# A change to a kernel

A Trainium2 kernel in raw Bass. Each change is traced through the code before it is run; then its result is given, and at the end why.

## The inputs

From the reference program:

~~~python
kernel_name = 'mk_cond_resid_d2_seqx_r2_cf0125'
_drawn_inputs = setup_inputs
def setup_inputs(seed: int=0):
    np.random.seed(seed)
    _w = jnp.asarray
    def _rec_inputs():
        import jax
        import jax.numpy as jnp
        _rk = jax.random.key(seed)
        x = -7.109e-05 + 0.9999 * jax.random.normal(jax.random.fold_in(_rk, 1), (128, 128, 1024), jnp.float32)
        _lenS = 128 - jax.random.randint(jax.random.fold_in(_rk, 7), (128,), 0, max(1, 128 // 4) + 1, jnp.int32)
        _lenS2 = 128 - jax.random.randint(jax.random.fold_in(_rk, 8), (128,), 0, max(1, 128 // 4) + 1, jnp.int32)
        itok_B_0_7 = jax.random.randint(jax.random.fold_in(_rk, 11), (128,), 0, 8, jnp.int32)
        itok_B_0_6 = jax.random.randint(jax.random.fold_in(_rk, 12), (128,), 0, 7, jnp.int32)
        return (x, itok_B_0_7, itok_B_0_6)
    x, itok_B_0_7, itok_B_0_6 = _rec_inputs()
    def _L0_cond_setup():
        import jax, jax.numpy as jnp
        import numpy as np
        B, C, D, T, N_SUBJECTS = (128, 128, 128, 1024, 8)
        key = jax.random.key(seed)
        kx, ks, kw = jax.random.split(key, 3)
        x = jax.random.normal(kx, (B, C, T), dtype=jnp.float32)
        subjects = jax.random.randint(ks, (B,), 0, N_SUBJECTS, dtype=jnp.int64)
        weights = jax.random.normal(kw, (N_SUBJECTS, C, D), dtype=jnp.float32) * (1.0 / C ** 0.5)
        return {'x': x, 'subjects': subjects, 'weights': weights}
    _L0_cond_all = _L0_cond_setup()
    _L0_cond_in = {k: v for k, v in _L0_cond_all.items() if k in ('weights',)}
    del _L0_cond_all
    def _L1_cond_setup():
        import jax, jax.numpy as jnp
        import numpy as np
        B, T, D_IN, D_OUT = (16, 1024, 1024, 1024)
        N_ADAPTERS, RANK = (8, 16)
        key = jax.random.key(seed)
        k_x, k_w, k_a, k_b, k_s, k_idx = jax.random.split(key, 6)
        x = jax.random.normal(k_x, (B, T, D_IN), dtype=jnp.float32)
        W = jax.random.normal(k_w, (D_OUT, D_IN), dtype=jnp.float32) * (1.0 / np.sqrt(D_IN))
        A = jax.random.normal(k_a, (N_ADAPTERS, RANK, D_IN), dtype=jnp.float32) * 0.02
        Bm = jax.random.normal(k_b, (N_ADAPTERS, D_OUT, RANK), dtype=jnp.float32) * 0.02
        scalings = jnp.ones((N_ADAPTERS,), dtype=jnp.float32)
        adapter_idx = jax.random.randint(k_idx, (B,), 0, N_ADAPTERS, dtype=jnp.int32)
        return {'x': x, 'W': W, 'A': A, 'Bm': Bm, 'scalings': scalings, 'adapter_idx': adapter_idx}
    _L1_cond_all = _L1_cond_setup()
    _L1_cond_in = {k: v for k, v in _L1_cond_all.items() if k in ('W', 'A', 'Bm', 'scalings')}
    del _L1_cond_all
    return {'x': x, 'itok_B_0_7': itok_B_0_7, 'itok_B_0_6': itok_B_0_6, 'L0_cond_weights': _L0_cond_in['weights'], 'L1_cond_W': _L1_cond_in['W'], 'L1_cond_A': _L1_cond_in['A'], 'L1_cond_Bm': _L1_cond_in['Bm'], 'L1_cond_scalings': _L1_cond_in['scalings']}
def setup_inputs(seed=0):
    import zlib
    import numpy as np
    out = dict(_drawn_inputs(seed))
    spreads = {'L1_cond_scalings': (1.0, 0.2)}
    factors = {}
    for name, (base, spread) in spreads.items():
        noise = np.random.default_rng([zlib.crc32(name.encode()), seed]).standard_normal(out[name].shape)
        drawn = base * np.exp(spread * noise) if base else spread * noise
        out[name] = jnp.asarray(drawn.astype(out[name].dtype))
    for name, factor in factors.items():
        out[name] = (out[name] * factor).astype(out[name].dtype)
    return out
~~~

## The kernel

This version passes the check below.

~~~python
from contextlib import ExitStack
import concourse.bass as bass
from concourse import mybir
P = 128
BANK = 512
UNROLL = 4
ALU = mybir.AluOpType
F32 = mybir.dt.float32
F32R = mybir.dt.float32r
I32 = mybir.dt.int32
def cond_resid_kernel(nc, x, subjects, adapters, w0, W, A, Bm, scalings, out):
    NB, C, T = x.shape
    NS, _, D = w0.shape
    O = W.shape[0]
    NA, RANK, _ = A.shape
    KT = T // P
    OT = O // P
    HALVES = O // BANK
    KPB = BANK // P
    TPU = BANK // (2 * C)
    UNITS = KT // TPU
    GROUPS = NB // UNROLL
    QUAD = 2 * RANK
    NQ = P // QUAD
    assert C == D == P and NA * RANK == P and QUAD == 32 and GROUPS >= 3
    with ExitStack() as ctx:
        def sb(name, shape, dt=F32, scope=ctx):
            return scope.enter_context(nc.sbuf_tensor(name, shape, dt))
        def psum(name, shape):
            return ctx.enter_context(nc.psum_tensor(name, shape, F32))
        def sem(name):
            return ctx.enter_context(nc.semaphore(name))
        m_hi = sb("m_hi", [P, KT, O], F32R)
        m_lo = sb("m_lo", [P, KT, O], F32R)
        atab = sb("atab", [P, NA, KT, QUAD], F32R)
        wtab = sb("wtab", [P, NS, 2, D], F32R)
        ident = sb("ident", [P, P])
        ids = sb("ids", [1, 2, NB], I32)
        scale = sb("scale", [P, 1])
        x_in = sb("x_in", [P, UNROLL, T])
        x_hi = sb("x_hi", [P, 2, T], F32R)
        x_lo = sb("x_lo", [P, 2, T], F32R)
        y = sb("y", [P, 2, KT, 2, C], F32R)
        w_now = sb("w_now", [P, 2, 2, D], F32R)
        a_now = sb("a_now", [P, 2, KT, NQ, QUAD], F32R)
        stack = sb("stack", [P, C], F32R)
        with ExitStack() as prep:
            w_raw = sb("w_raw", [P, KT, OT, P], F32, prep)
        b_tab = sb("b_tab", [P, NA, O], F32R)
        with ExitStack() as prep:
            bt_hi = sb("bt_hi", [P, O], F32R, prep)
            bt_lo = sb("bt_lo", [P, O], F32R, prep)
            sel_hi = sb("sel_hi", [P, NA, NQ, 2, RANK], F32R, prep)
            sel_lo = sb("sel_lo", [P, NA, NQ, 2, RANK], F32R, prep)
        z_out = sb("z_out", [P, UNROLL, O])
        with ExitStack() as prep:
            a_raw = sb("a_raw", [P, T], F32, prep)
            w0_raw = sb("w0_raw", [P, NS, D], F32, prep)
        b_now = sb("b_now", [P, 2, O], F32R)
        b_raw = sb("b_raw", [P, NA, OT, RANK])
        b_flat = sb("b_flat", [P, OT, NA, RANK])
        z_ps = psum("z_ps", [P, 2, HALVES, BANK])
        y_ps = psum("y_ps", [P, 2, TPU, 2, C])
        r_ps = psum("r_ps", [P, BANK])
        x_landed = [sem(f"x_landed{u}") for u in range(UNROLL)]
        w_landed = [sem(f"w_landed{k}") for k in range(KT)]
        small_landed = {n: sem(f"{n}_landed") for n in ("ids", "w0", "a", "b")}
        z_stored = [sem(f"z_stored{u}") for u in range(UNROLL)]
        ident_ready = sem("ident_ready")
        w0_biased = sem("w0_biased")
        wtab_hi = sem("wtab_hi")
        wtab_ready = sem("wtab_ready")
        at_turned = sem("at_turned")
        atab_hi = sem("atab_hi")
        atab_ready = sem("atab_ready")
        b_flat_ready = sem("b_flat_ready")
        bt_turned = sem("bt_turned")
        bt_scaled = sem("bt_scaled")
        bt_split = sem("bt_split")
        sel_zeroed = sem("sel_zeroed")
        sel_ready = sem("sel_ready")
        w_turned = sem("w_turned")
        m_biased = sem("m_biased")
        m_hi_ready = sem("m_hi_ready")
        m_ready = sem("m_ready")
        b_spread = sem("b_spread")
        btab_ready = [sem(f"btab_ready{h}") for h in range(HALVES)]
        x_hi_ready = sem("x_hi_ready")
        x_lo_ready = sem("x_lo_ready")
        w_staged = sem("w_staged")
        a_staged = sem("a_staged")
        b_staged = sem("b_staged")
        y_done = sem("y_done")
        y_hi_ready = sem("y_hi_ready")
        y_left = sem("y_left")
        y_lo_ready = sem("y_lo_ready")
        r_done = sem("r_done")
        r_hi_ready = sem("r_hi_ready")
        r_left = sem("r_left")
        stack_ready = sem("stack_ready")
        z_done = sem("z_done")
        z_copied = [sem(f"z_copied{h}") for h in range(HALVES)]
        MBANKS = KT * HALVES
        RING = 2 * HALVES
        def m_bank(n):
            return z_ps[:, (n % RING) // HALVES, n % HALVES, :]
        def y_bank(n):
            return y_ps[:, n, :, :, :].rearrange("p j h c -> p (j h) c")
        block = ctx.enter_context(nc.Block())
        @block.sync
        def _(sp):
            sp.dma_start(w0_raw[:, :, :], w0.rearrange("s c d -> c s d")).then_inc(small_landed["w0"], 16)
            sp.dma_start(x_in[:, 0, :], x[0]).then_inc(x_landed[0], 16)
            sp.dma_start(a_raw[:, :], A.rearrange("a r t -> (a r) t")).then_inc(small_landed["a"], 16)
            for k in range(KT):
                sp.dma_start(w_raw[:, k, :, :],
                             W[:, k * P:(k + 1) * P].rearrange("(n o) t -> o n t", o=P)).then_inc(w_landed[k], 16)
            for b in range(1, UNROLL):
                sp.dma_start(x_in[:, b, :], x[b]).then_inc(x_landed[b], 16)
            def step(g, u, last):
                if not last:
                    sp.wait_ge(x_hi_ready, UNROLL * g + u + 1)
                    sp.wait_ge(x_lo_ready, UNROLL * g + u + 1)
                    sp.dma_start(x_in[:, u, :], x[bass.ds(UNROLL * g + (UNROLL + u), 1), :, :].rearrange("b c t -> (b c) t"))\
                      .then_inc(x_landed[u], 16)
                for h in range(HALVES):
                    sp.wait_ge(z_copied[h], UNROLL * g + u + 1)
                sp.dma_start(out[bass.ds(UNROLL * g + u, 1), :, :].rearrange("b c t -> (b c) t"), z_out[:, u, :])\
                  .then_inc(z_stored[u], 16)
            with sp.Fori(0, GROUPS - 1) as g:
                for u in range(UNROLL):
                    step(g, u, False)
            for u in range(UNROLL):
                step(GROUPS - 1, u, True)
            for u in range(UNROLL):
                sp.wait_ge(z_stored[u], 16 * GROUPS)
        @block.gpsimd
        def _(pool):
            pool.dma_start(ids[0:1, 0, :], subjects.rearrange("(a b) -> a b", a=1)).then_inc(small_landed["ids"], 16)
            pool.dma_start(ids[0:1, 1, :], adapters.rearrange("(a b) -> a b", a=1)).then_inc(small_landed["ids"], 16)
            nc.gpsimd.memset(ident[:, :], 0.0).then_inc(ident_ready, 1)
            pool.wait_ge(ident_ready, 1)
            nc.gpsimd.affine_select(out=ident[:, :], in_=ident[:, :], compare_op=ALU.not_equal, fill=1.0,
                                    base=0, pattern=[[-1, P]], channel_multiplier=1).then_inc(ident_ready, 1)
            nc.gpsimd.memset(sel_hi[:, :, :, :, :].bitcast(F32), 0.0).then_inc(sel_zeroed, 1)
            nc.gpsimd.memset(sel_lo[:, :, :, :, :].bitcast(F32), 0.0).then_inc(sel_zeroed, 1)
            pool.wait_ge(ident_ready, 2)
            pool.wait_ge(sel_zeroed, 2)
            for q in range(NQ):
                sel = sel_hi if q % 2 == 0 else sel_lo
                for half in range(2):
                    nc.gpsimd.tensor_copy(sel[:, :, q, half, :],
                                          ident[:, :].rearrange("p (a r) -> p a r", r=RANK)).then_inc(sel_ready, 1)
            pool.wait_ge(small_landed["b"], 16 * (NA + 1))
            nc.gpsimd.tensor_copy(b_flat[:, :, :, :], b_raw[:, :, :, :].rearrange("p a n r -> p n a r"))\
              .then_inc(b_flat_ready, 1)
            pool.wait_ge(small_landed["ids"], 32)
            def stage(g, u, first):
                slot = u % 2
                again = not (first and u < 2)
                s = pool.value_load(ids[0:1, 0, bass.ds(UNROLL * g + u, 1)], min_val=0, max_val=NS - 1)
                a = pool.value_load(ids[0:1, 1, bass.ds(UNROLL * g + u, 1)], min_val=0, max_val=NA - 1)
                if first and u == 0:
                    pool.wait_ge(wtab_ready, 1)
                if again:
                    pool.wait_ge(y_done, UNITS * (UNROLL * g + u - 1))
                nc.gpsimd.tensor_copy(w_now[:, slot, :, :], wtab[:, bass.ds(s, 1), :, :].rearrange("p s h d -> p (s h) d"))\
                  .then_inc(w_staged, 1)
                if first and u == 0:
                    for h in range(HALVES):
                        pool.wait_ge(btab_ready[h], NA)
                if again:
                    pool.wait_ge(z_done, HALVES * (UNROLL * g + u - 1))
                nc.gpsimd.tensor_copy(b_now[:, slot, :], b_tab[:, bass.ds(a, 1), :].rearrange("p a o -> p (a o)"))\
                  .then_inc(b_staged, 1)
            for u in range(UNROLL):
                stage(0, u, True)
            with pool.Fori(1, GROUPS) as g:
                for u in range(UNROLL):
                    stage(g, u, False)
        @block.scalar
        def _(act):
            act.dma_start(b_raw[:, :, :, :].rearrange("p a n r -> p a (n r)"),
                          Bm.rearrange("a (p n) r -> p a (n r)", n=OT)).then_inc(small_landed["b"], 16)
            for a in range(NA):
                act.dma_start(scale[a * RANK:(a + 1) * RANK, :],
                              scalings[a:a + 1].rearrange("(a b) -> a b", a=1).to_broadcast([RANK, 1]))\
                   .then_inc(small_landed["b"], 16)
            act.wait_ge(w0_biased, 1)
            nc.scalar.copy(wtab[:, :, 0, :], w0_raw[:, :, :]).then_inc(wtab_hi, 1)
            act.wait_ge(x_landed[0], 16)
            nc.scalar.copy(x_hi[:, 0, :], x_in[:, 0, :]).then_inc(x_hi_ready, 1)
            for n in range(KT // KPB):
                act.wait_ge(at_turned, n + 1)
                nc.scalar.copy(atab[:, :, n * KPB:(n + 1) * KPB, 0:RANK].rearrange("p a k r -> p k a r"),
                               y_bank(n).rearrange("p k (a r) -> p k a r", r=RANK)).then_inc(atab_hi, 1)
            for n in range(MBANKS):
                k, h = n // HALVES, n % HALVES
                if k // KPB == h:
                    act.wait_ge(m_biased, k + 1)
                else:
                    act.wait_ge(w_turned, n + 1)
                nc.scalar.copy(m_hi[:, k, h * BANK:(h + 1) * BANK], m_bank(n)).then_inc(m_hi_ready, 1)
            for n in range(0, NA * HALVES, 2):
                act.wait_ge(b_spread, n + 1)
                a, h = n // HALVES, n % HALVES
                nc.scalar.copy(b_tab[:, a, h * BANK:(h + 1) * BANK], m_bank(n)).then_inc(btab_ready[h], 1)
            def split_x(g, u, first):
                act.wait_ge(x_landed[u], 16 * g + 16)
                if not (first and u < 2):
                    act.wait_ge(y_done, UNITS * (UNROLL * g + u - 1))
                nc.scalar.copy(x_hi[:, u % 2, :], x_in[:, u, :]).then_inc(x_hi_ready, 1)
            def stage_a(g, u, first):
                a = act.value_load(ids[0:1, 1, bass.ds(UNROLL * g + u, 1)], min_val=0, max_val=NA - 1)
                if not (first and u < 2):
                    act.wait_ge(r_done, UNROLL * g + u - 1)
                parts = atab[:, bass.ds(a, 1), :, :].rearrange("p a k r -> p (a k) r")
                nc.scalar.copy(a_now[:, u % 2, :, :, :], parts.unsqueeze(2).to_broadcast([P, KT, NQ, QUAD]))\
                  .then_inc(a_staged, 1)
            def split_y(g, u, n, first):
                if n == 0 and not (first and u < 2):
                    act.wait_ge(z_done, HALVES * (UNROLL * g + u - 1))
                act.wait_ge(y_done, UNITS * (UNROLL * g + u) + n + 1)
                tiles = slice(n * TPU, (n + 1) * TPU)
                nc.scalar.copy(y[:, u % 2, tiles, 0, :], y_ps[:, n % 2, :, 0, :]).then_inc(y_hi_ready, 1)
            def split_r(g, u, first):
                act.wait_ge(r_done, UNROLL * g + u + 1)
                if not (first and u == 0):
                    act.wait_ge(z_done, HALVES * (UNROLL * g + u))
                nc.scalar.copy(stack[:, :], r_ps[:, 0:C]).then_inc(r_hi_ready, 1)
            def copy_z(g, u, first):
                act.wait_ge(z_done, HALVES * (UNROLL * g + u) + 1)
                if not first:
                    act.wait_ge(z_stored[u], 16 * g)
                nc.scalar.copy(z_out[:, u, 0:BANK], z_ps[:, u % 2, 0, :]).then_inc(z_copied[0], 1)
            act.wait_ge(small_landed["ids"], 32)
            act.wait_ge(atab_ready, KT // KPB)
            stage_a(0, 0, True)
            split_x(0, 1, True)
            for n in range(UNITS):
                split_y(0, 0, n, True)
            def step(g, u, first, last):
                g1, u1, first1 = g + (u + 1) // UNROLL, (u + 1) % UNROLL, first and u + 1 < UNROLL
                g2, u2 = g + (u + 2) // UNROLL, (u + 2) % UNROLL
                next1, next2 = not (last and u == UNROLL - 1), not (last and u >= UNROLL - 2)
                split_r(g, u, first)
                if next1:
                    split_y(g1, u1, 0, first1)
                if next2:
                    split_x(g2, u2, False)
                if next1:
                    split_y(g1, u1, 1, first1)
                    stage_a(g1, u1, first1)
                copy_z(g, u, first)
                if next1:
                    split_y(g1, u1, 2, first1)
                    split_y(g1, u1, 3, first1)
            for u in range(UNROLL):
                step(0, u, True, False)
            with act.Fori(1, GROUPS - 1) as g:
                for u in range(UNROLL):
                    step(g, u, False, False)
            for u in range(UNROLL):
                step(GROUPS - 1, u, False, True)
        @block.vector
        def _(dve):
            dve.wait_ge(small_landed["w0"], 16)
            dve.wait_ge(ident_ready, 2)
            nc.vector.tensor_tensor(w0_raw[:, :, :], w0_raw[:, :, :],
                                    ident[:, :].unsqueeze(1).to_broadcast([P, NS, D]), ALU.add).then_inc(w0_biased, 1)
            dve.wait_ge(wtab_hi, 1)
            nc.vector.tensor_tensor(wtab[:, :, 1, :], w0_raw[:, :, :], wtab[:, :, 0, :], ALU.subtract)\
              .then_inc(wtab_ready, 1)
            dve.wait_ge(x_hi_ready, 1)
            nc.vector.tensor_tensor(x_lo[:, 0, :], x_in[:, 0, :], x_hi[:, 0, :], ALU.subtract).then_inc(x_lo_ready, 1)
            for n in range(KT // KPB):
                dve.wait_ge(atab_hi, n + 1)
                tiles = slice(n * KPB, (n + 1) * KPB)
                nc.vector.tensor_tensor(atab[:, :, tiles, RANK:QUAD].rearrange("p a k r -> p k a r"),
                                        y_bank(n).rearrange("p k (a r) -> p k a r", r=RANK),
                                        atab[:, :, tiles, 0:RANK].rearrange("p a k r -> p k a r"), ALU.subtract)\
                  .then_inc(atab_ready, 1)
            dve.wait_ge(small_landed["b"], 16 * (NA + 1))
            for n in range(HALVES):
                dve.wait_ge(bt_turned, n + 1)
                bank = y_bank(n)
                hi, lo = [t[:, :].rearrange("p (c k) -> p k c", k=OT)[:, n * KPB:(n + 1) * KPB, :] for t in (bt_hi, bt_lo)]
                nc.vector.tensor_scalar(bank, bank, scale[:, 0:1], None, ALU.mult).then_inc(bt_scaled, 1)
                dve.wait_ge(bt_scaled, n + 1)
                nc.vector.tensor_copy(hi, bank).then_inc(bt_split, 1)
                dve.wait_ge(bt_split, 2 * n + 1)
                nc.vector.tensor_tensor(lo, bank, hi, ALU.subtract).then_inc(bt_split, 1)
            def bias_m(n):
                k, h = n // HALVES, n % HALVES
                if k // KPB == h:
                    dve.wait_ge(w_turned, n + 1)
                    tile = m_bank(n)[:, (k % KPB) * P:(k % KPB + 1) * P]
                    nc.vector.tensor_tensor(tile, tile, ident[:, :], ALU.add).then_inc(m_biased, 1)
            bias_m(0)
            for n in range(MBANKS):
                if n + 1 < MBANKS:
                    bias_m(n + 1)
                k, h = n // HALVES, n % HALVES
                cols = slice(h * BANK, (h + 1) * BANK)
                dve.wait_ge(m_hi_ready, n + 1)
                nc.vector.tensor_tensor(m_lo[:, k, cols], m_bank(n), m_hi[:, k, cols], ALU.subtract).then_inc(m_ready, 1)
            for n in range(1, NA * HALVES, 2):
                dve.wait_ge(b_spread, n + 1)
                a, h = n // HALVES, n % HALVES
                nc.vector.tensor_copy(b_tab[:, a, h * BANK:(h + 1) * BANK], m_bank(n)).then_inc(btab_ready[h], 1)
            def split_x(g, u):
                dve.wait_ge(x_hi_ready, UNROLL * g + u + 1)
                nc.vector.tensor_tensor(x_lo[:, u % 2, :], x_in[:, u, :], x_hi[:, u % 2, :], ALU.subtract)\
                  .then_inc(x_lo_ready, 1)
            def split_y(g, u, n):
                unit = UNITS * (UNROLL * g + u) + n
                tiles = slice(n * TPU, (n + 1) * TPU)
                hi, lo = y[:, u % 2, tiles, 0, :], y[:, u % 2, tiles, 1, :]
                dve.wait_ge(y_hi_ready, unit + 1)
                nc.vector.tensor_tensor(lo, y_ps[:, n % 2, :, 0, :], hi, ALU.subtract).then_inc(y_left, 1)
                dve.wait_ge(y_left, unit + 1)
                nc.vector.tensor_tensor(lo, y_ps[:, n % 2, :, 1, :], lo, ALU.add).then_inc(y_lo_ready, 1)
            def split_r(g, u):
                lo = stack[P // 2:P, :]
                dve.wait_ge(r_hi_ready, UNROLL * g + u + 1)
                nc.vector.tensor_tensor(lo, r_ps[P // 2:P, 0:C], lo, ALU.subtract).then_inc(r_left, 1)
                dve.wait_ge(r_left, UNROLL * g + u + 1)
                nc.vector.tensor_tensor(lo, r_ps[P // 2:P, C:2 * C], lo, ALU.add).then_inc(stack_ready, 1)
            def copy_z(g, u, first):
                dve.wait_ge(z_done, HALVES * (UNROLL * g + u) + 2)
                if not first:
                    dve.wait_ge(z_stored[u], 16 * g)
                nc.vector.tensor_copy(z_out[:, u, BANK:2 * BANK], z_ps[:, u % 2, 1, :]).then_inc(z_copied[1], 1)
            split_x(0, 1)
            for n in range(UNITS):
                split_y(0, 0, n)
            def step(g, u, first, last):
                g1, u1 = g + (u + 1) // UNROLL, (u + 1) % UNROLL
                g2, u2 = g + (u + 2) // UNROLL, (u + 2) % UNROLL
                next1, next2 = not (last and u == UNROLL - 1), not (last and u >= UNROLL - 2)
                split_r(g, u)
                for n in range(UNITS if next1 else 0):
                    split_y(g1, u1, n)
                    if n == 0 and next2:
                        split_x(g2, u2)
                copy_z(g, u, first)
            for u in range(UNROLL):
                step(0, u, True, False)
            with dve.Fori(1, GROUPS - 1) as g:
                for u in range(UNROLL):
                    step(g, u, False, False)
            for u in range(UNROLL):
                step(GROUPS - 1, u, False, True)
        @block.tensor
        def _(pe):
            mm = nc.tensor.matmul
            pe.wait_ge(small_landed["a"], 16)
            pe.wait_ge(ident_ready, 2)
            for k in range(KT):
                turned = nc.tensor.transpose(y_bank(k // KPB)[:, k % KPB, :], a_raw[:, k * P:(k + 1) * P], ident[:, :])
                if k % KPB == KPB - 1:
                    turned.then_inc(at_turned, 1)
            pe.wait_ge(b_flat_ready, 1)
            for n in range(OT):
                if n % KPB == 0:
                    pe.wait_ge(atab_ready, n // KPB + 1)
                turned = nc.tensor.transpose(y_bank(n // KPB)[:, n % KPB, :],
                                             b_flat[:, n, :, :].rearrange("p a r -> p (a r)"), ident[:, :])
                if n % KPB == KPB - 1:
                    turned.then_inc(bt_turned, 1)
            for n in range(MBANKS):
                k, h = n // HALVES, n % HALVES
                if h == 0:
                    pe.wait_ge(w_landed[k], 16)
                if n >= RING:
                    pe.wait_ge(m_ready, n - RING + 1)
                for j in range(KPB):
                    turned = nc.tensor.transpose(m_bank(n)[:, j * P:(j + 1) * P], w_raw[:, k, h * KPB + j, :], ident[:, :])
                turned.then_inc(w_turned, 1)
            def first_layer(g, u, n, first):
                slot = u % 2
                if n == 0:
                    pe.wait_ge(w_staged, UNROLL * g + u + 1)
                    pe.wait_ge(x_lo_ready, UNROLL * g + u + 1)
                if not (first and u == 0 and n < 2):
                    pe.wait_ge(y_lo_ready, UNITS * (UNROLL * g + u) + n - 1)
                both = w_now[:, slot, :, :].rearrange("p h d -> p (h d)")
                for j in range(TPU):
                    k = n * TPU + j
                    cols = slice(k * P, (k + 1) * P)
                    yt = y_ps[:, n % 2, j, :, :].rearrange("p h c -> p (h c)")
                    mm(yt, x_hi[:, slot, cols], both, start=True, stop=False)
                    done = mm(yt, x_lo[:, slot, cols], both, start=False, stop=True)
                done.then_inc(y_done, 1)
            def rank_part(g, u, first):
                slot = u % 2
                pe.wait_ge(a_staged, UNROLL * g + u + 1)
                pe.wait_ge(y_lo_ready, UNITS * (UNROLL * g + u) + UNITS)
                if not (first and u == 0):
                    pe.wait_ge(stack_ready, UNROLL * g + u)
                for k in range(KT):
                    done = mm(r_ps[:, 0:2 * C], a_now[:, slot, k, :, :].rearrange("p q r -> p (q r)"),
                              y[:, slot, k, :, :].rearrange("p h c -> p (h c)"), start=(k == 0), stop=(k == KT - 1))
                done.then_inc(r_done, 1)
            def second_layer(g, u, h, ks, first):
                slot = u % 2
                if 0 in ks and not (first and u < 2):
                    pe.wait_ge(z_copied[h], UNROLL * g + u - 1)
                cols = slice(h * BANK, (h + 1) * BANK)
                z = z_ps[:, slot, h, :]
                for k in ks:
                    mm(z, y[:, slot, k, 0, :], m_hi[:, k, cols], start=(k == 0), stop=False)
                    mm(z, y[:, slot, k, 0, :], m_lo[:, k, cols], start=False, stop=False)
                    mm(z, y[:, slot, k, 1, :], m_hi[:, k, cols], start=False, stop=False)
            def add_rank_part(g, u, h):
                if h == 0:
                    pe.wait_ge(stack_ready, UNROLL * g + u + 1)
                    pe.wait_ge(b_staged, UNROLL * g + u + 1)
                mm(z_ps[:, u % 2, h, :], stack[:, :], b_now[:, u % 2, h * BANK:(h + 1) * BANK], start=False, stop=True)\
                    .then_inc(z_done, 1)
            pe.wait_ge(m_ready, MBANKS)
            pe.wait_ge(bt_split, 2 * HALVES)
            pe.wait_ge(sel_ready, 2 * NQ)
            for n in range(NA * HALVES):
                a, h = n // HALVES, n % HALVES
                cols = slice(h * BANK, (h + 1) * BANK)
                if n >= RING:
                    pe.wait_ge(btab_ready[h], (n - RING) // HALVES + 1)
                mm(m_bank(n), sel_hi[:, a, :, :, :].rearrange("p q h r -> p (q h r)"), bt_hi[:, cols], start=True, stop=False)
                mm(m_bank(n), sel_lo[:, a, :, :, :].rearrange("p q h r -> p (q h r)"), bt_lo[:, cols], start=False, stop=True)\
                    .then_inc(b_spread, 1)
            for h in range(HALVES):
                pe.wait_ge(btab_ready[h], NA)
            for n in range(UNITS):
                first_layer(0, 0, n, True)
            def step(g, u, first, last):
                g1, u1, first1 = g + (u + 1) // UNROLL, (u + 1) % UNROLL, first and u + 1 < UNROLL
                rank_part(g, u, first)
                for n in range(UNITS):
                    if not (last and u == UNROLL - 1):
                        first_layer(g1, u1, n, first1)
                    h, part = n * HALVES // UNITS, n % (UNITS // HALVES)
                    tiles = KT * HALVES // UNITS
                    second_layer(g, u, h, range(part * tiles, (part + 1) * tiles), first)
                    if (part + 1) * tiles == KT:
                        add_rank_part(g, u, h)
            for u in range(UNROLL):
                step(0, u, True, False)
            with pe.Fori(1, GROUPS - 1) as g:
                for u in range(UNROLL):
                    step(g, u, False, False)
            for u in range(UNROLL):
                step(GROUPS - 1, u, False, True)
INPUTS = ["x", "itok_B_0_7", "itok_B_0_6", "L0_cond_weights", "L1_cond_W", "L1_cond_A", "L1_cond_Bm",
          "L1_cond_scalings"]
def kernel(**inputs):
    import numpy as np
    import concourse.bacc as bacc
    from concourse.bass_utils import run_bass_kernel_spmd
    nc = bacc.Bacc("TRN2", target_bir_lowering=False, num_devices=1)
    arrays, args = {}, []
    for name in INPUTS:
        a = np.ascontiguousarray(inputs[name])
        arrays[f"in_{name}"] = a
        args.append(nc.dram_tensor(f"in_{name}", a.shape, mybir.dt.from_np(a.dtype), kind="ExternalInput").ap())
    shape = inputs["x"].shape
    args.append(nc.dram_tensor("out_0", shape, F32, kind="ExternalOutput").ap())
    cond_resid_kernel(nc, *args)
    r = run_bass_kernel_spmd(nc, [arrays], core_ids=[0])
    return r.results[0]["out_0"]
~~~

## The check

Each version is built for the chip and then run in the instruction-level simulator with its race detector on. The run must end, and the outputs must be finite and agree with the reference within bounds. A version can fail by a data race, a semaphore race, a deadlock, NaN or inf, wrong values, a read of memory that it has not written, or a refusal by the build. The simulator fills memory that was never written with NaN and refuses most reads of bytes that still belong to an earlier tile. The race detector takes semaphore waits and drains, with what follows from them, as order. Queue order serves between TensorE's matmuls and transposes, except in the row-tile case below; on another engine it does not order a compute instruction's write after an earlier compute instruction's read, whatever the distance. It also counts as data races, when nothing orders them, two engines on one PSUM bank and 32-partition quadrant, reads included; two matmuls from different row tiles of one tiling mode into one bank and quadrant; and two Pool instructions in which different Q7 cores both read or both write the same 16 partitions, the cores being counted from each operand's start partition. A wait on an engine's compute instruction covers its earlier compute instructions. Most reads of SBUF or PSUM bytes last written under another tensor's name are refused, padding included.

## Change 1, to the kernel above

~~~diff
--- before.py
+++ after.py
@@ -22,7 +22,7 @@
     GROUPS = NB // UNROLL
     QUAD = 2 * RANK
     NQ = P // QUAD
-    assert C == D == P and NA * RANK == P and QUAD == 32 and GROUPS >= 3
+    assert C == D == P and UNITS == 4 and HALVES == 2 and NA * RANK == P and QUAD == 32 and GROUPS >= 3
     with ExitStack() as ctx:
         def sb(name, shape, dt=F32, scope=ctx):
             return scope.enter_context(nc.sbuf_tensor(name, shape, dt))
@@ -64,7 +64,7 @@
         r_ps = psum("r_ps", [P, BANK])
         x_landed = [sem(f"x_landed{u}") for u in range(UNROLL)]
         w_landed = [sem(f"w_landed{k}") for k in range(KT)]
-        small_landed = {n: sem(f"{n}_landed") for n in ("ids", "w0", "a", "b")}
+        small_landed = {n: sem(f"{n}_landed") for n in ("ids", "w0", "a", "b", "scale")}
         z_stored = [sem(f"z_stored{u}") for u in range(UNROLL)]
         ident_ready = sem("ident_ready")
         w0_biased = sem("w0_biased")
@@ -104,17 +104,24 @@
         RING = 2 * HALVES
         def m_bank(n):
             return z_ps[:, (n % RING) // HALVES, n % HALVES, :]
-        def y_bank(n):
+        def a_bank(n):
             return y_ps[:, n, :, :, :].rearrange("p j h c -> p (j h) c")
+        def b_bank(n):
+            return z_ps[:, 1, n, :].rearrange("p (k c) -> p k c", c=P)
+        def spread_bank(n):
+            return z_ps[:, 1, n % HALVES, :]
         block = ctx.enter_context(nc.Block())
         @block.sync
         def _(sp):
-            sp.dma_start(w0_raw[:, :, :], w0.rearrange("s c d -> c s d")).then_inc(small_landed["w0"], 16)
-            sp.dma_start(x_in[:, 0, :], x[0]).then_inc(x_landed[0], 16)
-            sp.dma_start(a_raw[:, :], A.rearrange("a r t -> (a r) t")).then_inc(small_landed["a"], 16)
             for k in range(KT):
                 sp.dma_start(w_raw[:, k, :, :],
                              W[:, k * P:(k + 1) * P].rearrange("(n o) t -> o n t", o=P)).then_inc(w_landed[k], 16)
+                if k == KT // 2:
+                    sp.dma_start(w0_raw[:, :, :], w0.rearrange("s c d -> c s d")).then_inc(small_landed["w0"], 16)
+            sp.dma_start(x_in[:, 0, :], x[0]).then_inc(x_landed[0], 16)
+            sp.dma_start(a_raw[:, :], A.rearrange("a r t -> (a r) t")).then_inc(small_landed["a"], 16)
+            sp.dma_start(b_raw[:, :, :, :].rearrange("p a n r -> p a (n r)"),
+                         Bm.rearrange("a (p n) r -> p a (n r)", n=OT)).then_inc(small_landed["b"], 16)
             for b in range(1, UNROLL):
                 sp.dma_start(x_in[:, b, :], x[b]).then_inc(x_landed[b], 16)
             def step(g, u, last):
@@ -151,49 +158,50 @@
                 for half in range(2):
                     nc.gpsimd.tensor_copy(sel[:, :, q, half, :],
                                           ident[:, :].rearrange("p (a r) -> p a r", r=RANK)).then_inc(sel_ready, 1)
-            pool.wait_ge(small_landed["b"], 16 * (NA + 1))
-            nc.gpsimd.tensor_copy(b_flat[:, :, :, :], b_raw[:, :, :, :].rearrange("p a n r -> p n a r"))\
-              .then_inc(b_flat_ready, 1)
+            pool.wait_ge(small_landed["w0"], 16)
+            nc.gpsimd.tensor_tensor(w0_raw[:, :, :], w0_raw[:, :, :],
+                                    ident[:, :].unsqueeze(1).to_broadcast([P, NS, D]), ALU.add).then_inc(w0_biased, 1)
+            pool.wait_ge(wtab_hi, 1)
+            nc.gpsimd.tensor_tensor(wtab[:, :, 1, :], w0_raw[:, :, :], wtab[:, :, 0, :], ALU.subtract)\
+              .then_inc(wtab_ready, 1)
             pool.wait_ge(small_landed["ids"], 32)
-            def stage(g, u, first):
-                slot = u % 2
-                again = not (first and u < 2)
+            def stage_w(g, u, first):
                 s = pool.value_load(ids[0:1, 0, bass.ds(UNROLL * g + u, 1)], min_val=0, max_val=NS - 1)
+                if not (first and u < 2):
+                    pool.wait_ge(y_done, UNITS * (UNROLL * g + u - 1))
+                nc.gpsimd.tensor_copy(w_now[:, u % 2, :, :], wtab[:, bass.ds(s, 1), :, :].rearrange("p s h d -> p (s h) d"))\
+                  .then_inc(w_staged, 1)
+            def stage_b(g, u, first):
                 a = pool.value_load(ids[0:1, 1, bass.ds(UNROLL * g + u, 1)], min_val=0, max_val=NA - 1)
-                if first and u == 0:
-                    pool.wait_ge(wtab_ready, 1)
-                if again:
-                    pool.wait_ge(y_done, UNITS * (UNROLL * g + u - 1))
-                nc.gpsimd.tensor_copy(w_now[:, slot, :, :], wtab[:, bass.ds(s, 1), :, :].rearrange("p s h d -> p (s h) d"))\
-                  .then_inc(w_staged, 1)
                 if first and u == 0:
                     for h in range(HALVES):
                         pool.wait_ge(btab_ready[h], NA)
-                if again:
+                if not (first and u < 2):
                     pool.wait_ge(z_done, HALVES * (UNROLL * g + u - 1))
-                nc.gpsimd.tensor_copy(b_now[:, slot, :], b_tab[:, bass.ds(a, 1), :].rearrange("p a o -> p (a o)"))\
+                nc.gpsimd.tensor_copy(b_now[:, u % 2, :], b_tab[:, bass.ds(a, 1), :].rearrange("p a o -> p (a o)"))\
                   .then_inc(b_staged, 1)
-            for u in range(UNROLL):
-                stage(0, u, True)
-            with pool.Fori(1, GROUPS) as g:
+            def step(g, u, first, last):
+                if not (last and u == UNROLL - 1):
+                    stage_w(g + (u + 1) // UNROLL, (u + 1) % UNROLL, first and u + 1 < UNROLL)
+                stage_b(g, u, first)
+            pool.wait_ge(wtab_ready, 1)
+            stage_w(0, 0, True)
+            pool.wait_ge(small_landed["b"], 16)
+            nc.gpsimd.tensor_copy(b_flat[:, :, :, :], b_raw[:, :, :, :].rearrange("p a n r -> p n a r"))\
+              .then_inc(b_flat_ready, 1)
+            for u in range(UNROLL):
+                step(0, u, True, False)
+            with pool.Fori(1, GROUPS - 1) as g:
                 for u in range(UNROLL):
-                    stage(g, u, False)
+                    step(g, u, False, False)
+            for u in range(UNROLL):
+                step(GROUPS - 1, u, False, True)
         @block.scalar
         def _(act):
-            act.dma_start(b_raw[:, :, :, :].rearrange("p a n r -> p a (n r)"),
-                          Bm.rearrange("a (p n) r -> p a (n r)", n=OT)).then_inc(small_landed["b"], 16)
             for a in range(NA):
                 act.dma_start(scale[a * RANK:(a + 1) * RANK, :],
                               scalings[a:a + 1].rearrange("(a b) -> a b", a=1).to_broadcast([RANK, 1]))\
-                   .then_inc(small_landed["b"], 16)
-            act.wait_ge(w0_biased, 1)
-            nc.scalar.copy(wtab[:, :, 0, :], w0_raw[:, :, :]).then_inc(wtab_hi, 1)
-            act.wait_ge(x_landed[0], 16)
-            nc.scalar.copy(x_hi[:, 0, :], x_in[:, 0, :]).then_inc(x_hi_ready, 1)
-            for n in range(KT // KPB):
-                act.wait_ge(at_turned, n + 1)
-                nc.scalar.copy(atab[:, :, n * KPB:(n + 1) * KPB, 0:RANK].rearrange("p a k r -> p k a r"),
-                               y_bank(n).rearrange("p k (a r) -> p k a r", r=RANK)).then_inc(atab_hi, 1)
+                   .then_inc(small_landed["scale"], 16)
             for n in range(MBANKS):
                 k, h = n // HALVES, n % HALVES
                 if k // KPB == h:
@@ -201,10 +209,15 @@
                 else:
                     act.wait_ge(w_turned, n + 1)
                 nc.scalar.copy(m_hi[:, k, h * BANK:(h + 1) * BANK], m_bank(n)).then_inc(m_hi_ready, 1)
-            for n in range(0, NA * HALVES, 2):
-                act.wait_ge(b_spread, n + 1)
-                a, h = n // HALVES, n % HALVES
-                nc.scalar.copy(b_tab[:, a, h * BANK:(h + 1) * BANK], m_bank(n)).then_inc(btab_ready[h], 1)
+                if n == MBANKS * 3 // 4:
+                    act.wait_ge(w0_biased, 1)
+                    nc.scalar.copy(wtab[:, :, 0, :], w0_raw[:, :, :]).then_inc(wtab_hi, 1)
+            act.wait_ge(x_landed[0], 16)
+            nc.scalar.copy(x_hi[:, 0, :], x_in[:, 0, :]).then_inc(x_hi_ready, 1)
+            for n in range(KT // KPB):
+                act.wait_ge(at_turned, n + 1)
+                nc.scalar.copy(atab[:, :, n * KPB:(n + 1) * KPB, 0:RANK].rearrange("p a k r -> p k a r"),
+                               a_bank(n).rearrange("p k (a r) -> p k a r", r=RANK)).then_inc(atab_hi, 1)
             def split_x(g, u, first):
                 act.wait_ge(x_landed[u], 16 * g + 16)
                 if not (first and u < 2):
@@ -233,12 +246,16 @@
                 if not first:
                     act.wait_ge(z_stored[u], 16 * g)
                 nc.scalar.copy(z_out[:, u, 0:BANK], z_ps[:, u % 2, 0, :]).then_inc(z_copied[0], 1)
+            def fill_b_tab():
+                for n in range(0, NA * HALVES, HALVES):
+                    act.wait_ge(b_spread, n + 1)
+                    nc.scalar.copy(b_tab[:, n // HALVES, 0:BANK], spread_bank(n)).then_inc(btab_ready[0], 1)
+            for n in range(UNITS):
+                split_y(0, 0, n, True)
             act.wait_ge(small_landed["ids"], 32)
             act.wait_ge(atab_ready, KT // KPB)
             stage_a(0, 0, True)
             split_x(0, 1, True)
-            for n in range(UNITS):
-                split_y(0, 0, n, True)
             def step(g, u, first, last):
                 g1, u1, first1 = g + (u + 1) // UNROLL, (u + 1) % UNROLL, first and u + 1 < UNROLL
                 g2, u2 = g + (u + 2) // UNROLL, (u + 2) % UNROLL
@@ -246,15 +263,20 @@
                 split_r(g, u, first)
                 if next1:
                     split_y(g1, u1, 0, first1)
+                if first and u == 0:
+                    fill_b_tab()
                 if next2:
                     split_x(g2, u2, False)
                 if next1:
                     split_y(g1, u1, 1, first1)
                     stage_a(g1, u1, first1)
-                copy_z(g, u, first)
+                if not (first and u == 0):
+                    copy_z(g, u, first)
                 if next1:
                     split_y(g1, u1, 2, first1)
                     split_y(g1, u1, 3, first1)
+                if first and u == 0:
+                    copy_z(g, u, first)
             for u in range(UNROLL):
                 step(0, u, True, False)
             with act.Fori(1, GROUPS - 1) as g:
@@ -264,32 +286,6 @@
                 step(GROUPS - 1, u, False, True)
         @block.vector
         def _(dve):
-            dve.wait_ge(small_landed["w0"], 16)
-            dve.wait_ge(ident_ready, 2)
-            nc.vector.tensor_tensor(w0_raw[:, :, :], w0_raw[:, :, :],
-                                    ident[:, :].unsqueeze(1).to_broadcast([P, NS, D]), ALU.add).then_inc(w0_biased, 1)
-            dve.wait_ge(wtab_hi, 1)
-            nc.vector.tensor_tensor(wtab[:, :, 1, :], w0_raw[:, :, :], wtab[:, :, 0, :], ALU.subtract)\
-              .then_inc(wtab_ready, 1)
-            dve.wait_ge(x_hi_ready, 1)
-            nc.vector.tensor_tensor(x_lo[:, 0, :], x_in[:, 0, :], x_hi[:, 0, :], ALU.subtract).then_inc(x_lo_ready, 1)
-            for n in range(KT // KPB):
-                dve.wait_ge(atab_hi, n + 1)
-                tiles = slice(n * KPB, (n + 1) * KPB)
-                nc.vector.tensor_tensor(atab[:, :, tiles, RANK:QUAD].rearrange("p a k r -> p k a r"),
-                                        y_bank(n).rearrange("p k (a r) -> p k a r", r=RANK),
-                                        atab[:, :, tiles, 0:RANK].rearrange("p a k r -> p k a r"), ALU.subtract)\
-                  .then_inc(atab_ready, 1)
-            dve.wait_ge(small_landed["b"], 16 * (NA + 1))
-            for n in range(HALVES):
-                dve.wait_ge(bt_turned, n + 1)
-                bank = y_bank(n)
-                hi, lo = [t[:, :].rearrange("p (c k) -> p k c", k=OT)[:, n * KPB:(n + 1) * KPB, :] for t in (bt_hi, bt_lo)]
-                nc.vector.tensor_scalar(bank, bank, scale[:, 0:1], None, ALU.mult).then_inc(bt_scaled, 1)
-                dve.wait_ge(bt_scaled, n + 1)
-                nc.vector.tensor_copy(hi, bank).then_inc(bt_split, 1)
-                dve.wait_ge(bt_split, 2 * n + 1)
-                nc.vector.tensor_tensor(lo, bank, hi, ALU.subtract).then_inc(bt_split, 1)
             def bias_m(n):
                 k, h = n // HALVES, n % HALVES
                 if k // KPB == h:
@@ -304,10 +300,6 @@
                 cols = slice(h * BANK, (h + 1) * BANK)
                 dve.wait_ge(m_hi_ready, n + 1)
                 nc.vector.tensor_tensor(m_lo[:, k, cols], m_bank(n), m_hi[:, k, cols], ALU.subtract).then_inc(m_ready, 1)
-            for n in range(1, NA * HALVES, 2):
-                dve.wait_ge(b_spread, n + 1)
-                a, h = n // HALVES, n % HALVES
-                nc.vector.tensor_copy(b_tab[:, a, h * BANK:(h + 1) * BANK], m_bank(n)).then_inc(btab_ready[h], 1)
             def split_x(g, u):
                 dve.wait_ge(x_hi_ready, UNROLL * g + u + 1)
                 nc.vector.tensor_tensor(x_lo[:, u % 2, :], x_in[:, u, :], x_hi[:, u % 2, :], ALU.subtract)\
@@ -331,9 +323,33 @@
                 if not first:
                     dve.wait_ge(z_stored[u], 16 * g)
                 nc.vector.tensor_copy(z_out[:, u, BANK:2 * BANK], z_ps[:, u % 2, 1, :]).then_inc(z_copied[1], 1)
-            split_x(0, 1)
+            def split_b():
+                dve.wait_ge(small_landed["scale"], 16 * NA)
+                for n in range(OT // KPB):
+                    dve.wait_ge(bt_turned, n + 1)
+                    bank = b_bank(n)
+                    hi, lo = [t[:, :].rearrange("p (c k) -> p k c", k=OT)[:, n * KPB:(n + 1) * KPB, :] for t in (bt_hi, bt_lo)]
+                    nc.vector.tensor_scalar(bank, bank, scale[:, 0:1], None, ALU.mult).then_inc(bt_scaled, 1)
+                    dve.wait_ge(bt_scaled, n + 1)
+                    nc.vector.tensor_copy(hi, bank).then_inc(bt_split, 1)
+                    dve.wait_ge(bt_split, 2 * n + 1)
+                    nc.vector.tensor_tensor(lo, bank, hi, ALU.subtract).then_inc(bt_split, 1)
+            def fill_b_tab():
+                for n in range(1, NA * HALVES, HALVES):
+                    dve.wait_ge(b_spread, n + 1)
+                    nc.vector.tensor_copy(b_tab[:, n // HALVES, BANK:2 * BANK], spread_bank(n)).then_inc(btab_ready[1], 1)
+            split_x(0, 0)
+            for n in range(KT // KPB):
+                dve.wait_ge(atab_hi, n + 1)
+                tiles = slice(n * KPB, (n + 1) * KPB)
+                nc.vector.tensor_tensor(atab[:, :, tiles, RANK:QUAD].rearrange("p a k r -> p k a r"),
+                                        a_bank(n).rearrange("p k (a r) -> p k a r", r=RANK),
+                                        atab[:, :, tiles, 0:RANK].rearrange("p a k r -> p k a r"), ALU.subtract)\
+                  .then_inc(atab_ready, 1)
             for n in range(UNITS):
                 split_y(0, 0, n)
+            split_b()
+            split_x(0, 1)
             def step(g, u, first, last):
                 g1, u1 = g + (u + 1) // UNROLL, (u + 1) % UNROLL
                 g2, u2 = g + (u + 2) // UNROLL, (u + 2) % UNROLL
@@ -341,6 +357,8 @@
                 split_r(g, u)
                 for n in range(UNITS if next1 else 0):
                     split_y(g1, u1, n)
+                    if n == 0 and first and u == 0:
+                        fill_b_tab()
                     if n == 0 and next2:
                         split_x(g2, u2)
                 copy_z(g, u, first)
@@ -354,20 +372,7 @@
         @block.tensor
         def _(pe):
             mm = nc.tensor.matmul
-            pe.wait_ge(small_landed["a"], 16)
             pe.wait_ge(ident_ready, 2)
-            for k in range(KT):
-                turned = nc.tensor.transpose(y_bank(k // KPB)[:, k % KPB, :], a_raw[:, k * P:(k + 1) * P], ident[:, :])
-                if k % KPB == KPB - 1:
-                    turned.then_inc(at_turned, 1)
-            pe.wait_ge(b_flat_ready, 1)
-            for n in range(OT):
-                if n % KPB == 0:
-                    pe.wait_ge(atab_ready, n // KPB + 1)
-                turned = nc.tensor.transpose(y_bank(n // KPB)[:, n % KPB, :],
-                                             b_flat[:, n, :, :].rearrange("p a r -> p (a r)"), ident[:, :])
-                if n % KPB == KPB - 1:
-                    turned.then_inc(bt_turned, 1)
             for n in range(MBANKS):
                 k, h = n // HALVES, n % HALVES
                 if h == 0:
@@ -377,6 +382,11 @@
                 for j in range(KPB):
                     turned = nc.tensor.transpose(m_bank(n)[:, j * P:(j + 1) * P], w_raw[:, k, h * KPB + j, :], ident[:, :])
                 turned.then_inc(w_turned, 1)
+            pe.wait_ge(small_landed["a"], 16)
+            for k in range(KT):
+                turned = nc.tensor.transpose(a_bank(k // KPB)[:, k % KPB, :], a_raw[:, k * P:(k + 1) * P], ident[:, :])
+                if k % KPB == KPB - 1:
+                    turned.then_inc(at_turned, 1)
             def first_layer(g, u, n, first):
                 slot = u % 2
                 if n == 0:
@@ -418,21 +428,45 @@
                     pe.wait_ge(b_staged, UNROLL * g + u + 1)
                 mm(z_ps[:, u % 2, h, :], stack[:, :], b_now[:, u % 2, h * BANK:(h + 1) * BANK], start=False, stop=True)\
                     .then_inc(z_done, 1)
-            pe.wait_ge(m_ready, MBANKS)
-            pe.wait_ge(bt_split, 2 * HALVES)
-            pe.wait_ge(sel_ready, 2 * NQ)
-            for n in range(NA * HALVES):
+            def turn_b():
+                pe.wait_ge(m_ready, MBANKS)
+                pe.wait_ge(b_flat_ready, 1)
+                for n in range(OT):
+                    turned = nc.tensor.transpose(b_bank(n // KPB)[:, n % KPB, :],
+                                                 b_flat[:, n, :, :].rearrange("p a r -> p (a r)"), ident[:, :])
+                    if n % KPB == KPB - 1:
+                        turned.then_inc(bt_turned, 1)
+            def spread_b(n):
                 a, h = n // HALVES, n % HALVES
                 cols = slice(h * BANK, (h + 1) * BANK)
-                if n >= RING:
-                    pe.wait_ge(btab_ready[h], (n - RING) // HALVES + 1)
-                mm(m_bank(n), sel_hi[:, a, :, :, :].rearrange("p q h r -> p (q h r)"), bt_hi[:, cols], start=True, stop=False)
-                mm(m_bank(n), sel_lo[:, a, :, :, :].rearrange("p q h r -> p (q h r)"), bt_lo[:, cols], start=False, stop=True)\
-                    .then_inc(b_spread, 1)
-            for h in range(HALVES):
-                pe.wait_ge(btab_ready[h], NA)
+                if n == 0:
+                    pe.wait_ge(bt_split, 2 * HALVES)
+                    pe.wait_ge(sel_ready, 2 * NQ)
+                if a >= 1:
+                    pe.wait_ge(btab_ready[h], a)
+                mm(spread_bank(n), sel_hi[:, a, :, :, :].rearrange("p q h r -> p (q h r)"), bt_hi[:, cols],
+                   start=True, stop=False)
+                mm(spread_bank(n), sel_lo[:, a, :, :, :].rearrange("p q h r -> p (q h r)"), bt_lo[:, cols],
+                   start=False, stop=True).then_inc(b_spread, 1)
+            pe.wait_ge(atab_ready, KT // KPB)
             for n in range(UNITS):
                 first_layer(0, 0, n, True)
+            turn_b()
+            def first_step():
+                rank_part(0, 0, True)
+                first_layer(0, 1, 0, True)
+                for k in range(KT):
+                    second_layer(0, 0, 0, [k], True)
+                    for n in range(HALVES * k * NA // KT, HALVES * (k + 1) * NA // KT):
+                        spread_b(n)
+                first_layer(0, 1, 1, True)
+                second_layer(0, 0, 1, range(KT // 2), True)
+                first_layer(0, 1, 2, True)
+                second_layer(0, 0, 1, range(KT // 2, KT - 1), True)
+                first_layer(0, 1, 3, True)
+                second_layer(0, 0, 1, [KT - 1], True)
+                add_rank_part(0, 0, 0)
+                add_rank_part(0, 0, 1)
             def step(g, u, first, last):
                 g1, u1, first1 = g + (u + 1) // UNROLL, (u + 1) % UNROLL, first and u + 1 < UNROLL
                 rank_part(g, u, first)
@@ -444,7 +478,10 @@
                     second_layer(g, u, h, range(part * tiles, (part + 1) * tiles), first)
                     if (part + 1) * tiles == KT:
                         add_rank_part(g, u, h)
-            for u in range(UNROLL):
+            first_step()
+            for h in range(HALVES):
+                pe.wait_ge(btab_ready[h], NA)
+            for u in range(1, UNROLL):
                 step(0, u, True, False)
             with pe.Fori(1, GROUPS - 1) as g:
                 for u in range(UNROLL):
~~~

### Trace

1. Hunks in order.
- The assert adds UNITS == 4 and HALVES == 2. `small_landed` gains "scale".
- `y_bank` becomes `a_bank` (y_ps). `b_bank` and `spread_bank` are new views of z_ps[:, 1, 0..1].
- SP issues the W loads first, w0 after k = 4, then x[0], A and Bm.
- Pool takes the w0 add and the wtab subtract. `stage` splits into `stage_w` (one item ahead) and `stage_b`, and b_flat moves after `stage_w(0, 0)`.
- ACT runs the m loop first, with the wtab hi copy at n = 12, then x_hi and atab. `fill_b_tab` goes inside step (0, 0), where `copy_z` moves to the end.
- DVE loses the w0 work, reorders atab, and gains `split_b` and `fill_b_tab`.
- PE runs W transposes, A transposes, first layer, `turn_b`, then `first_step` with the spread matmuls woven in.

2. Sizes and aliases. UNROLL 4, GROUPS 32, KT = OT = 8, TPU 2, UNITS 4, HALVES 2, MBANKS 16, RING 4, so the assert holds. No SBUF tensor is added. If closed scopes give their bytes back, b_tab (32 KiB) lies on w_raw (32 KiB); z_out's four 4 KiB slots lie on bt_hi, bt_lo, sel_hi, sel_lo; b_now slot 0 lies on a_raw and slot 1 on w0_raw. Each reuse now happens at a different time, so each needs checking.

3. Ident on DVE. The block `dve.wait_ge(ident_ready, 2)` is gone, yet `bias_m` reads ident. Is that read ordered? `bias_m` waits `w_turned, n + 1`, and PE executes `pe.wait_ge(ident_ready, 2)` before those transposes. The order follows through PE.

4. w0 on Pool. Pool waits ident_ready 2 and w0 16, adds in place, and increments w0_biased. ACT at n = 12 waits w0_biased 1, copies hi, and increments wtab_hi. Pool waits wtab_hi 1 and subtracts. Pool's own read after its own write is covered, because ACT had waited on that write. `pool.wait_ge(wtab_ready, 1)` precedes `stage_w(0, 0)`. Could this deadlock? Before the add, Pool needs only its own memsets and the w0 load, so ACT's pause at n = 12 ends. All operands are SBUF tensors spanning 128 partitions from partition 0, so no Q7 core reads another core's output. The Trainium skill lists tensor_tensor among GPSIMD operations, and F32R outputs from Pool already occur.

5. A transposes. PE fills y_ps banks 0 and 1 and increments at_turned to 1 and 2. ACT copies bank n; DVE waits `atab_hi, n + 1` before reading the same bank. PE then does `pe.wait_ge(atab_ready, KT // KPB)`, value 2, before first_layer writes y_ps. No two engines share a bank unordered. DVE reaches atab after `split_x(0, 0)`, whose x_hi_ready 1 comes from ACT ahead of ACT's atab copies.

6. first_layer(0, 0). n = 0 needs w_staged 1 and x_lo_ready 1, both produced above. n = 2 waits y_lo_ready 1 and n = 3 waits 2. ACT now runs its four `split_y(0, 0, n)` before `stage_a(0, 0)`, and DVE runs its four before `split_b`, so these waits are met. A later first_layer(0, 1, 0) waits y_lo_ready 3, which frees bank 0 from unit 2.

7. turn_b. Are z_ps[1, 0] and [1, 1] free? They last held m banks 14 and 15. `pe.wait_ge(m_ready, MBANKS)` waits for 16; each DVE subtract had waited m_hi_ready, so ACT's reads are included. b_flat_ready comes from Pool after `stage_w(0, 0)` and the Bm load, neither of which depends on turn_b. bt_turned reaches 1 at n = 3 and 2 at n = 7. DVE scales bank 0 while PE may fill bank 1: different banks.

8. split_b. Scale waits 16 * 8 = 128, the full total of the eight loads, so no partial count is trusted. bt_scaled n + 1 orders the scaled read, and bt_split 2n + 1 orders lo's read of hi. The total is 4. `spread_b(0)` waits bt_split 4 and sel_ready 8 (four quads times two halves) before overwriting z_ps[1, 0]. DVE is then out of both banks.

9. Spread loop. For k, the range is 2k to 2k + 2, so a = k and h = 0, 1. At k = 0 there is no btab wait and none is needed. At k = 1, n = 2 waits btab_ready[0] 1 and n = 3 waits btab_ready[1] 1. At k = 7 the waits are 7. ACT alone reads h = 0 after b_spread 1, 3, ..., 15; DVE alone reads h = 1 after 2, 4, ..., 16. The h = 0 spread is never overwritten before ACT's copy. Between them second_layer accumulates in z_ps[0, 0], another bank, so `start=True` on the spread bank does not clear its bits.

10. Do ACT and DVE reach `fill_b_tab`? PE issues rank_part(0, 0) (a_staged 1, y_lo_ready 4), then first_layer(0, 1, 0). The latter needs w_staged 2, which `stage_w(0, 1)` supplies with no wait and before stage_b, and x_lo_ready 2, which DVE supplies after split_b. ACT has done stage_a, split_x(0, 1), split_r at r_done 1, and split_y(0, 1, 0) at y_done 5. DVE follows with r_hi_ready 1 and y_hi_ready 5. Both then enter the fill while PE spreads. No cycle appears.

11. Rest of first_step. first_layer(0, 1, 1) waits y_lo_ready 4; n = 2 waits 5; n = 3 waits 6. ACT after its fill does split_x(0, 2) at y_done 4, split_y 1, stage_a(0, 1), split_y 2 and split_y 3. Putting copy_z last avoids waiting for z_done 1 ahead of y units that PE needs first. Pool's `stage_b(0, 0)` waits both btab_ready at 8 and gives b_staged 1. The two add_rank_part calls give z_done 1 and 2 in that order, matching copy_z's +1 on ACT and +2 on DVE.

12. z slot 1 at step (0, 1). second_layer(0, 1, h) has no z_copied wait, since first and u < 2. Can it overwrite an unread spread? After `first_step()` PE waits `btab_ready[h], NA` for both halves, so the last copies by both engines are complete.

13. Alias timing. b_tab writes follow b_spread, hence all PE reads of w_raw. b_now slot 0 follows btab_ready 8, hence the A transposes; slot 1 also follows wtab_hi and wtab_ready, the last reads of w0_raw. z_out[0] is written after z_done, later in PE order than every spread that read bt_hi; slots 1 to 3 come later still. DVE's own earlier reads of bt_hi are covered because PE waited bt_split. Every reused range is rewritten in full before its reader.

14. Steady Pool loop. For item i, stage_w(i + 1) waits y_done 4i, which frees slot (i + 1) % 2 from item i - 1. stage_b(i) waits z_done 2(i - 1), which frees its slot from item i - 2. Item 2 waits z_done 2. In the middle, step (5, 3) stages item 24 through g + 1, u = 0. Step (31, 3) skips stage_w, leaving 128 of each. PE at step i needs w_staged i + 2, behind stage_b(i - 1) with z_done 2(i - 2) and behind y_done 4i, both already passed.

15. Weighing. No fault was met. The riskiest new access is the reuse of z_ps[:, 1] for turned B, then spreads, then item 1's result. It is closed by `pe.wait_ge(bt_split, 2 * HALVES)`, the per-adapter `btab_ready[h], a`, and the NA waits after first_step. The remaining doubt is whether the builder accepts the mixed F32 and F32R subtract on Pool. The forecast is a pass.

Verdict before the run: it passes the check (chance of passing: 90 in 100).

### Result

The version passed the check.

## Why change 1 passed

A near version deadlocked:

~~~text
DeadlockException: Deadlock detected!
simulate(): machine quiescent with 26 timeline(s) still parked — deadlock:
  core 0 I-1210: parked on SemWait { wait: SyncWait { sync_type: semaphore, id: 147, ant_name: Some("y_hi_ready"), wait_mode: sem_ge_imm, wait_value: Some(5), wait_reg: None }, receive_overhead_ns: 7 }
  core 0 I-1719: parked on SemWait { wait: SyncWait { sync_type: semaphore, id: 143, ant_name: Some("w_staged"), wait_mode: sem_ge_imm, wait_value: Some(2), wait_reg: None }, receive_overhead_ns: 12 }
[cut]
~~~

From that version to this one:

~~~diff
--- before.py
+++ after.py
@@ -165,31 +165,36 @@
             nc.gpsimd.tensor_tensor(wtab[:, :, 1, :], w0_raw[:, :, :], wtab[:, :, 0, :], ALU.subtract)\
               .then_inc(wtab_ready, 1)
+            pool.wait_ge(small_landed["ids"], 32)
+            def stage_w(g, u, first):
+                s = pool.value_load(ids[0:1, 0, bass.ds(UNROLL * g + u, 1)], min_val=0, max_val=NS - 1)
+                if not (first and u < 2):
+                    pool.wait_ge(y_done, UNITS * (UNROLL * g + u - 1))
+                nc.gpsimd.tensor_copy(w_now[:, u % 2, :, :], wtab[:, bass.ds(s, 1), :, :].rearrange("p s h d -> p (s h) d"))\
+                  .then_inc(w_staged, 1)
+            def stage_b(g, u, first):
+                a = pool.value_load(ids[0:1, 1, bass.ds(UNROLL * g + u, 1)], min_val=0, max_val=NA - 1)
+                if first and u == 0:
+                    for h in range(HALVES):
+                        pool.wait_ge(btab_ready[h], NA)
+                if not (first and u < 2):
+                    pool.wait_ge(z_done, HALVES * (UNROLL * g + u - 1))
+                nc.gpsimd.tensor_copy(b_now[:, u % 2, :], b_tab[:, bass.ds(a, 1), :].rearrange("p a o -> p (a o)"))\
+                  .then_inc(b_staged, 1)
+            def step(g, u, first, last):
+                if not (last and u == UNROLL - 1):
+                    stage_w(g + (u + 1) // UNROLL, (u + 1) % UNROLL, first and u + 1 < UNROLL)
+                stage_b(g, u, first)
+            pool.wait_ge(wtab_ready, 1)
+            stage_w(0, 0, True)
             pool.wait_ge(small_landed["b"], 16)
             nc.gpsimd.tensor_copy(b_flat[:, :, :, :], b_raw[:, :, :, :].rearrange("p a n r -> p n a r"))\
               .then_inc(b_flat_ready, 1)
-            pool.wait_ge(small_landed["ids"], 32)
-            def stage(g, u, first):
-                slot = u % 2
-                again = not (first and u < 2)
-                s = pool.value_load(ids[0:1, 0, bass.ds(UNROLL * g + u, 1)], min_val=0, max_val=NS - 1)
-                a = pool.value_load(ids[0:1, 1, bass.ds(UNROLL * g + u, 1)], min_val=0, max_val=NA - 1)
-                if first and u == 0:
-                    pool.wait_ge(wtab_ready, 1)
-                if again:
-                    pool.wait_ge(y_done, UNITS * (UNROLL * g + u - 1))
-                nc.gpsimd.tensor_copy(w_now[:, slot, :, :], wtab[:, bass.ds(s, 1), :, :].rearrange("p s h d -> p (s h) d"))\
-                  .then_inc(w_staged, 1)
-                if first and u == 0:
-                    for h in range(HALVES):
-                        pool.wait_ge(btab_ready[h], NA)
-                if again:
-                    pool.wait_ge(z_done, HALVES * (UNROLL * g + u - 1))
-                nc.gpsimd.tensor_copy(b_now[:, slot, :], b_tab[:, bass.ds(a, 1), :].rearrange("p a o -> p (a o)"))\
-                  .then_inc(b_staged, 1)
-            for u in range(UNROLL):
-                stage(0, u, True)
-            with pool.Fori(1, GROUPS) as g:
+            for u in range(UNROLL):
+                step(0, u, True, False)
+            with pool.Fori(1, GROUPS - 1) as g:
                 for u in range(UNROLL):
-                    stage(g, u, False)
+                    step(g, u, False, False)
+            for u in range(UNROLL):
+                step(GROUPS - 1, u, False, True)
         @block.scalar
         def _(act):
~~~

The weakest place is the start-up order between Pool and PE. `first_step` issues `first_layer(0, 1, 0, True)` before any `spread_b`, and that first layer waits for `w_staged` 2. The spreads raise `b_spread`, and the ACT and DVE copies that wait for it raise `btab_ready`.

In the near version `stage(0, 0)` copied `w_now`, then waited `btab_ready[h]` at NA = 8 before finishing. The second `w_staged` increment, in `stage(0, 1)`, stood behind that wait. PE waited for Pool's second staging, and Pool waited for spreads that PE had not issued.

The message prints `w_staged` 2, which is PE's wait, and `y_hi_ready` 5, which is DVE's wait for unit 4. That unit needs the same first layer, so DVE is a follower. The message names no engines and is cut, so Pool's parked wait is inferred, likely `btab_ready`.

Here `step` calls `stage_w(g + (u + 1) // UNROLL, ...)` before `stage_b(g, u, first)`. `stage_w(0, 1)` has no wait, since `first and u < 2`, so `w_staged` reaches 2 before Pool meets the `btab_ready` wait. The rule comes from the code: a wait blocks all later instructions in its engine's stream.

The trace in hindsight. The forecast was right. Step 10 decided it: `stage_w(0, 1)` comes "with no wait and before stage_b", exactly what the near version lacked. Step 14 carried the same order through the loop; its counts 4i, 2(i - 1) and 128 recount correctly.

Step 4 has a small false phrase: Pool "needs only its own memsets and the w0 load". `ident_ready` 2 also needs `affine_select`, and the `sel` copies stand earlier in the queue. None of these depends on ACT, so the conclusion holds.

Step 11 gives a wrong reason for moving `copy_z`: before `z_done` 1 PE waits for `y_lo_ready` only up to 6, which `split_y` 0 and 1 of item 1 supply, and those stand ahead of `copy_z` in either place. The move only lets ACT split units 2 and 3 without waiting for `z_done` 1; the conclusion holds.

The doubt in step 15 about the F32 and F32R subtract on Pool is settled for the build and simulator; a chip run is not run.

To carry over. When one engine's staging is split or a consumer's prologue is reordered, list each producer's waits ahead of the increment the consumer needs first, and check that none needs work the consumer issues later.
